# Feed-forward output projection: folding the two partition halves of the accumulator before the fp32r hi/lo split, with new hand-offs between ScalarE, GpSimd, VectorE and TensorE

A Trainium2 kernel in raw Bass, reviewed for correctness before it was run.

## The reference

~~~python
import numpy as np
import jax
import jax.numpy as jnp
def _softmax(x, axis=-1):
    return jax.nn.softmax(x, axis=axis)
def _gelu(x):
    return jax.nn.gelu(x, approximate=True)
def _silu(x):
    return jax.nn.silu(x)
def _sigmoid(x):
    return jax.nn.sigmoid(x)
def _layernorm(x, axis=-1, eps=1e-05):
    m = jnp.mean(x, axis=axis, keepdims=True)
    v = jnp.var(x, axis=axis, keepdims=True)
    return (x - m) / jnp.sqrt(v + eps)
def _scatter_add(tgt, idx, src, axis=0):
    return tgt.at[idx].add(src)
def _segment_sum(src, seg, n):
    return jax.ops.segment_sum(src, seg, n)
kernel_name = 'mk_seq_postln_d1_jaxref_r2_eba977'
def setup_inputs(seed: int=0):
    np.random.seed(seed)
    _w = jnp.asarray
    def _L0_attn_setup():
        import jax, jax.numpy as jnp
        import numpy as np
        D_MODEL = 512
        N_HEADS = 16
        NUM_PATTERN = 32
        HEAD_DIM = D_MODEL // N_HEADS
        def sparsemax(z):
            S = z.shape[-1]
            z_sorted = -jnp.sort(-z, axis=-1)
            cum = jnp.cumsum(z_sorted, axis=-1)
            k = jnp.arange(1, S + 1, dtype=z.dtype)
            support = 1.0 + k * z_sorted > cum
            k_sup = jnp.sum(support, axis=-1, keepdims=True)
            cum_sel = jnp.take_along_axis(cum, k_sup - 1, axis=-1)
            tau = (cum_sel - 1.0) / k_sup.astype(z.dtype)
            return jnp.maximum(z - tau, 0.0)
        key = jax.random.key(seed)
        ks = jax.random.split(key, 10)
        s = 1.0 / np.sqrt(D_MODEL)
        inp = {'query': jax.random.normal(ks[0], (8, 2048, D_MODEL), dtype=jnp.float32), 'key_param': jax.random.normal(ks[1], (1, NUM_PATTERN, D_MODEL), dtype=jnp.float32), 'Wq': jax.random.normal(ks[2], (D_MODEL, N_HEADS * HEAD_DIM), dtype=jnp.float32) * s, 'bq': jnp.zeros((N_HEADS * HEAD_DIM,), dtype=jnp.float32), 'Wk': jax.random.normal(ks[3], (D_MODEL, N_HEADS * HEAD_DIM), dtype=jnp.float32) * s, 'bk': jnp.zeros((N_HEADS * HEAD_DIM,), dtype=jnp.float32), 'Wv': jax.random.normal(ks[4], (N_HEADS * HEAD_DIM, N_HEADS * HEAD_DIM), dtype=jnp.float32) * s, 'bv': jnp.zeros((N_HEADS * HEAD_DIM,), dtype=jnp.float32), 'Wo': jax.random.normal(ks[5], (N_HEADS * HEAD_DIM, D_MODEL), dtype=jnp.float32) * s, 'bo': jnp.zeros((D_MODEL,), dtype=jnp.float32)}
        return inp
    _L0_attn_in = _L0_attn_setup()
    def _L0_ffn_setup():
        import jax, jax.numpy as jnp
        import numpy as np
        D_MODEL = 512
        M = 64
        INNER = 16
        key = jax.random.key(seed)
        ks = jax.random.split(key, 9)
        def init(k, shape, fan_in):
            bound = 1.0 / np.sqrt(fan_in)
            return jax.random.uniform(k, shape, jnp.float32, -bound, bound)
        x = jax.random.normal(ks[0], (16, 2048, D_MODEL), dtype=jnp.float32)
        Win = init(ks[1], (D_MODEL, M), D_MODEL)
        bin_ = init(ks[2], (M,), D_MODEL)
        W1 = init(ks[3], (M, INNER), 1)
        b1 = init(ks[4], (M, INNER), 1)
        W2 = init(ks[5], (M, INNER), INNER)
        b2 = init(ks[6], (M,), INNER)
        Wout = init(ks[7], (M, D_MODEL), M)
        bout = init(ks[8], (D_MODEL,), M)
        return {'x': x, 'Win': Win, 'bin_': bin_, 'W1': W1, 'b1': b1, 'W2': W2, 'b2': b2, 'Wout': Wout, 'bout': bout}
    _L0_ffn_in = _L0_ffn_setup()
    _d = {'L0_attn_query': _L0_attn_in['query'], 'L0_attn_key_param': _L0_attn_in['key_param'], 'L0_attn_Wq': _L0_attn_in['Wq'], 'L0_attn_bq': _L0_attn_in['bq'], 'L0_attn_Wk': _L0_attn_in['Wk'], 'L0_attn_bk': _L0_attn_in['bk'], 'L0_attn_Wv': _L0_attn_in['Wv'], 'L0_attn_bv': _L0_attn_in['bv'], 'L0_attn_Wo': _L0_attn_in['Wo'], 'L0_attn_bo': _L0_attn_in['bo'], 'L0_ffn_Win': _L0_ffn_in['Win'], 'L0_ffn_bin_': _L0_ffn_in['bin_'], 'L0_ffn_W1': _L0_ffn_in['W1'], 'L0_ffn_b1': _L0_ffn_in['b1'], 'L0_ffn_W2': _L0_ffn_in['W2'], 'L0_ffn_b2': _L0_ffn_in['b2'], 'L0_ffn_Wout': _L0_ffn_in['Wout'], 'L0_ffn_bout': _L0_ffn_in['bout']}
    _x0 = _d['L0_attn_query']
    _d['L0_attn_query'] = jax.random.normal(jax.random.fold_in(jax.random.key(seed), 1), (16, 1024, 512), dtype=_x0.dtype)
    del _x0
    return _d
def reference(L0_attn_query, L0_attn_key_param, L0_attn_Wq, L0_attn_bq, L0_attn_Wk, L0_attn_bk, L0_attn_Wv, L0_attn_bv, L0_attn_Wo, L0_attn_bo, L0_ffn_Win, L0_ffn_bin_, L0_ffn_W1, L0_ffn_b1, L0_ffn_W2, L0_ffn_b2, L0_ffn_Wout, L0_ffn_bout):
    def _L0_attn_ref(query, key_param, Wq, bq, Wk, bk, Wv, bv, Wo, bo):
        import jax, jax.numpy as jnp
        import numpy as np
        D_MODEL = 512
        N_HEADS = 16
        NUM_PATTERN = 32
        HEAD_DIM = D_MODEL // N_HEADS
        def sparsemax(z):
            S = z.shape[-1]
            z_sorted = -jnp.sort(-z, axis=-1)
            cum = jnp.cumsum(z_sorted, axis=-1)
            k = jnp.arange(1, S + 1, dtype=z.dtype)
            support = 1.0 + k * z_sorted > cum
            k_sup = jnp.sum(support, axis=-1, keepdims=True)
            cum_sel = jnp.take_along_axis(cum, k_sup - 1, axis=-1)
            tau = (cum_sel - 1.0) / k_sup.astype(z.dtype)
            return jnp.maximum(z - tau, 0.0)
        B, L, _ = query.shape
        S = key_param.shape[1]
        H, E = (N_HEADS, HEAD_DIM)
        D = HEAD_DIM
        k = jnp.broadcast_to(key_param, (B, S, D_MODEL))
        queries = (query @ Wq + bq).reshape(B, L, H, E)
        keys_flat = k @ Wk + bk
        values = (keys_flat @ Wv + bv).reshape(B, S, H, D)
        keys = keys_flat.reshape(B, S, H, E)
        scale = 1.0 / np.sqrt(E)
        scores = jnp.einsum('blhe,bshe->bhls', queries, keys)
        A = sparsemax(scale * scores)
        out = jnp.einsum('bhls,bshd->blhd', A, values)
        out = jnp.transpose(out, (0, 2, 1, 3)).reshape(B, L, H * D)
        return out @ Wo + bo
    def _L0_ffn_ref(x, Win, bin_, W1, b1, W2, b2, Wout, bout):
        import jax, jax.numpy as jnp
        import numpy as np
        D_MODEL = 512
        M = 64
        INNER = 16
        s = jnp.einsum('btd,dm->btm', x, Win) + bin_
        h = jax.nn.relu(s[..., None] * W1 + b1)
        g = jnp.einsum('btmh,mh->btm', h, W2) + b2
        out = jnp.einsum('btm,md->btd', g, Wout) + bout
        return out
    x = L0_attn_query
    x = _layernorm(x + _L0_attn_ref(x, L0_attn_key_param, L0_attn_Wq, L0_attn_bq, L0_attn_Wk, L0_attn_bk, L0_attn_Wv, L0_attn_bv, L0_attn_Wo, L0_attn_bo), axis=-1)
    x = _layernorm(x + _L0_ffn_ref(x, L0_ffn_Win, L0_ffn_bin_, L0_ffn_W1, L0_ffn_b1, L0_ffn_W2, L0_ffn_b2, L0_ffn_Wout, L0_ffn_bout), axis=-1)
    return x
_drawn_inputs = setup_inputs
def setup_inputs(seed=0):
    import zlib
    import numpy as np
    out = dict(_drawn_inputs(seed))
    spreads = {'L0_attn_bq': (0.0, 0.1),
     'L0_attn_bk': (0.0, 0.1),
     'L0_attn_bv': (0.0, 0.1),
     'L0_attn_bo': (0.0, 0.1)}
    factors = {'L0_ffn_bin_': 8.0}
    for name, (base, spread) in spreads.items():
        noise = np.random.default_rng([zlib.crc32(name.encode()), seed]).standard_normal(out[name].shape)
        drawn = base * np.exp(spread * noise) if base else spread * noise
        out[name] = jnp.asarray(drawn.astype(out[name].dtype))
    for name, factor in factors.items():
        out[name] = (out[name] * factor).astype(out[name].dtype)
    return out
~~~

## The kernel before

This version passed the check below.

Parts that the change does not touch are left out, as marked.

~~~python
from contextlib import ExitStack
import concourse.bass as bass
from concourse import mybir
F32 = mybir.dt.float32
F32R = mybir.dt.float32r
BF16 = mybir.dt.bfloat16
I32 = mybir.dt.int32
ALU = mybir.AluOpType
ACT = mybir.ActivationFunctionType
AX = mybir.AxisListType
P = 128
GROUP = 4
UNROLL = 16
LOWEST = -3.0e38
EPS = 1e-5
LAG_X = 0
LAG_SCORE = 1
LAG_SIDE = 2
LAG_STEP = 3
LAG_COUNT = 4
LAG_CHECK = 8
LAG_PROB = 9
LAG_G = 22
LAG_XB = 22
LAG_WO = 23
LAG_NORM1 = 24
LAG_Y = 25
LAG_YT = 26
LAG_S = 27
LAG_HINGE = 30
LAG_SPLIT = 34
LAG_OUT = 34
LAG_NORM2 = 35
LAG_FINAL = 36
LAG_BOUT = 27
FILL = 3
def build_kernel(nc, query, key_param, Wq, bq, Wk, bk, Wv, bv, Wo, bo,
                 Win, bin_, W1, b1, W2, b2, Wout, bout, out):
    B, L, D = query.shape
    S = key_param.shape[1]
    M, INNER = W1.shape
    HD = Wq.shape[1]
    E = 32
    H = HD // E
    C = D // P
    TILES = B * L // P
    KH = M * INNER // P
    HPC = P // S
    SCALE = 1.0 / float(E) ** 0.5
    TOP = 8
    assert D == HD == H * S == 512 and E == S == 32 and M * 2 == P and TILES % UNROLL == 0
    HALF = L // H
# ... lines 53 to 56 left out
    with ExitStack() as ctx:
        def sb(name, shape, dt=F32):
            return ctx.enter_context(nc.sbuf_tensor(name, shape, dt))
        def sem(name):
            return ctx.enter_context(nc.semaphore(name))
        XR, YR, OR, UR, HR = 4, 16, 4, 8, 2
        GR, STAGES = 2, 2
# ... lines 64 to 88 left out
        sum1 = sb("sum1", [P, 2])
        minus_mean1 = sb("minus_mean1", [P, 2])
        shift_sq1 = sb("shift_sq1", [P, 2])
        var1 = sb("var1", [P, 2])
        ve1 = sb("ve1", [P, 1])
        rstd1 = sb("rstd1", [P, 2])
        shift1 = sb("shift1", [P, 2])
        y_sb = sb("y_sb", [P, YR, D])
        yT = sb("yT", [P, C, P])
        s_sb = sb("s_sb", [P, 2, GROUP * P])
        hinge = sb("hinge", [P, HR, GROUP * P])
        acc = sb("acc", [P, GROUP * P])
        acc_lo = sb("acc_lo", [P, GROUP * P], F32R)
        acc_hi = sb("acc_hi", [P, GROUP * P], F32R)
        sum2 = sb("sum2", [P, 2])
        minus_mean2 = sb("minus_mean2", [P, 2])
        shift_sq2 = sb("shift_sq2", [P, 2])
        var2 = sb("var2", [P, 2])
        ve2 = sb("ve2", [P, 1])
        rstd2 = sb("rstd2", [P, 2])
        shift2 = sb("shift2", [P, 2])
        o_sb = sb("o_sb", [P, OR, D])
        A_hi = sb("A_hi", [P, C, D], F32R)
        A_lo = sb("A_lo", [P, C, D], F32R)
        G_sb = sb("G_sb", [P, GR, C, D])
        V_rep, VT_rep = G_sb[:, 0].rearrange("p c n -> p (c n)"), G_sb[:, 1, 0, :]
        G_dram = nc.dram_tensor("G_of_heads", [H, P, C * D], F32, kind="Internal").ap()
# ... lines 116 to 127 left out
        b2c = sb("b2c", [P, 1])
        ident = sb("ident", [P, P])
        go_on = sb("go_on", [P, H, TOP])
        rank_inv = sb("rank_inv", [P, S])
        minus_half = sb("minus_half", [P, 1])
        eps = sb("eps", [P, 1])
        per_row = sb("per_row", [P, 1])
        per_row_sq = sb("per_row_sq", [P, 1])
        rest = cum[:].rearrange("p h k -> p (h k)").rearrange("p (a s) -> p a s", s=S)
        ranked = top8[:].rearrange("p h k -> p (h k)").rearrange("p (a s) -> p a s", s=S)
        ones_s = sb("ones_s", [P, S])
        tau_some = sb("tau_some", [P, HPC])
        last_hi, last_lo = A_hi[:, 0, :], A_lo[:, 0, :]
        Wk_sb, Wv_sb, Wq_sb, Wo_sb = (y_sb[:, n * C:(n + 1) * C, :] for n in range(4))
        WqT = u_flat[:, 0:C * D].rearrange("p (c n) -> p c n", c=C)
        kp_sb, c_full, bv_row = (
            hinge[0:S, 0, :], hinge[0:1, 1, :], s_sb[0:1, 1, :])
        Wout_sb = s_sb[:, 0, :]
        K_blk = acc[:].rearrange("p (c n) -> p c n", c=C)
        bk_c = sb("bk_c", [P, C])
        bq_c = sb("bq_c", [P, C])
        kpT = o_sb[:, 0, 0:C * S].rearrange("p (c n) -> p c n", c=C)
        keysT4 = o_sb[:, 1, :].rearrange("p (c n) -> p c n", c=C)
        banks = [ctx.enter_context(nc.psum_tensor(f"bank{i}", [P, 512], F32)) for i in range(8)]
        xT_ps, z_ps, uT_ps, o_ps, ys_ps, f_ps = (
# ... lines 153 to 165 left out
        s_u, s_uT, s_p, s_o = sem("s_u"), sem("s_uT"), sem("s_p"), sem("s_o")
        s_V, s_Vc = sem("s_V"), sem("s_Vc")
        s_vT, s_vTc, s_Gmm, s_Gev = sem("s_vT"), sem("s_vTc"), sem("s_Gmm"), sem("s_Gev")
        s_Gst = [sem(f"s_Gst{r}") for r in range(STAGES)]
        s_G = [sem(f"s_G{r}") for r in range(GR)]
        s_xr = [sem(f"s_xr{i}") for i in range(YR)]
        s_r1, s_mean1, s_var1, s_ve1, s_rstd1, s_shift1 = (
            sem("s_r1"), sem("s_mean1"), sem("s_var1"), sem("s_ve1"), sem("s_rstd1"), sem("s_shift1"))
        s_yb = sem("s_yb")
        s_y, s_yT, s_yTc, s_s = sem("s_y"), sem("s_yT"), sem("s_yTc"), sem("s_s")
        s_sc = sem("s_sc")
        s_hinge, s_acc = sem("s_hinge"), sem("s_acc")
        s_acchi, s_acclo = sem("s_acchi"), sem("s_acclo")
        s_f, s_r2, s_mean2, s_var2 = sem("s_f"), sem("s_r2"), sem("s_mean2"), sem("s_var2")
        s_foldc, s_folds = sem("s_foldc"), sem("s_folds")
        s_ve2, s_rstd2, s_shift2, s_final = sem("s_ve2"), sem("s_rstd2"), sem("s_shift2"), sem("s_final")
        s_const, s_wload, s_smm, s_sev, s_ready = (
            sem("s_const"), sem("s_wload"), sem("s_smm"), sem("s_sev"), sem("s_ready"))
        s_wkeys, s_wq = sem("s_wkeys"), sem("s_wq")
        s_zero, s_blk, s_c = sem("s_zero"), sem("s_blk"), sem("s_c")
        block = ctx.enter_context(nc.Block())
        SLOTS = TILES + FILL * UNROLL
        def slots(eng, slot):
            for turn in range(SLOTS // UNROLL):
                for j in range(UNROLL):
# ... lines 191 to 197 left out
        LAST = TILES - GROUP
        ALONE_S = TILES - LAG_YT
        ALONE_F = TILES + UNROLL - LAG_OUT
        def s_place(i):
            return xT_ps if i >= ALONE_S else ys_ps
        def f_place(i):
            return uT_ps if i >= ALONE_F and i % 2 else f_ps
        def hinges(turn, j, half):
            n = turn * UNROLL + j - LAG_HINGE
            lead, q = n - n % GROUP, n % GROUP
            if 0 <= lead < LAST:
                return [(lead, 2 * q + half)]
            if lead == LAST and 2 * q < GROUP:
                return [(lead, 4 * q + 2 * half), (lead, 4 * q + 2 * half + 1)]
            return []
        def split_lead(turn, j):
            n = turn * UNROLL + j - LAG_SPLIT
            if n == LAST - 2:
                return LAST
            return n if 0 <= n < LAST and n % GROUP == 0 else None
        def split_of(lead):
            return (last_hi, last_lo) if lead == LAST else (acc_hi[:], acc_lo[:])
        def so_far(turn, j, lag):
            n = turn * UNROLL + j - lag + 1
            return min(max(n, 0), TILES) if isinstance(n, int) else n
        def pair_place(turn, i):
            return (turn + i // UNROLL) % 2 * (H * C * P)
        def turns_of(turn, j, lag, ring):
            return turn * (UNROLL // ring) + (j - lag) // ring
        def batches(turn, j, half):
            lead = j - LAG_PROB
            if lead % GROUP < 2 and in_range(turn, j, LAG_PROB):
                yield lead - lead % GROUP, 2 * (lead % GROUP) + half
        def u_of(i):
# ... lines 232 to 236 left out
        PIECES = H * C
        FIRST_UNIT = 5
# ... lines 239 to 241 left out
        def piece(k):
            return k // (HPC * C), k // HPC % C, k % HPC
        def group_of(turn, i):
            return turn * (UNROLL // GROUP) + i // GROUP
        KEY_LOADS, Q_LOADS, WLOADS = 3, 2, 17
        FILLS = 12 + S
        CONSTS = FILLS + 4
        @block.sync
        def _(sp):
# ... lines 251 to 274 left out
            for n, (dst, src) in enumerate(loads):
# ... lines 276 to 278 left out
                s_load = s_wkeys if n < KEY_LOADS else s_wq if n < KEY_LOADS + Q_LOADS else s_wload
                sp.dma_start(dst, src, allow_slow_non_contiguous=True).then_inc(s_load, 16)
            assert len(loads) == KEY_LOADS + Q_LOADS + WLOADS
            LAG_STORE = LAG_FINAL + 2
# ... lines 283 to 330 left out
            for r in range(OR):
                sp.wait_ge(s_store[r], 32 * (TILES // OR))
        @block.gpsimd
        def _(pool):
            nc.gpsimd.memset(b2c[:], 0.0).then_inc(s_zero, 1)
            nc.gpsimd.memset(ident[:], 0.0).then_inc(s_const, 1)
            nc.gpsimd.memset(go_on[:], 1.0).then_inc(s_const, 1)
            nc.gpsimd.memset(ones_s[:], 1.0).then_inc(s_const, 1)
            nc.gpsimd.memset(K_blk, 0.0).then_inc(s_const, 1)
            nc.gpsimd.memset(bias_rows[:].bitcast(F32), 0.0).then_inc(s_const, 1)
            nc.gpsimd.memset(pick_c[:].bitcast(F32), 0.0).then_inc(s_const, 1)
            nc.gpsimd.memset(ones_row, 1.0).then_inc(s_const, 1)
            nc.gpsimd.memset(minus_half[:], -0.5).then_inc(s_const, 1)
            nc.gpsimd.memset(eps[:], EPS).then_inc(s_const, 1)
            nc.gpsimd.memset(per_row[:], -1.0 / D).then_inc(s_const, 1)
            nc.gpsimd.memset(per_row_sq[:], -1.0 / D ** 1.5).then_inc(s_const, 1)
            for k in range(S):
                nc.gpsimd.memset(rank_inv[:, k:k + 1], 1.0 / (k + 1)).then_inc(s_const, 1)
            nc.gpsimd.memset(ones_col[:], 1.0).then_inc(s_const, 1)
            pool.wait_ge(s_const, FILLS)
            nc.gpsimd.memset(go_on[:, :, 0:1], 0.0).then_inc(s_const, 1)
            for n, row in enumerate((0, E)):
                pool.wait_ge(s_const, FILLS + 1 + n)
                nc.gpsimd.memset(pick_c[row:row + 1, :].bitcast(F32), 1.0).then_inc(s_const, 1)
            pool.wait_ge(s_const, FILLS + 3)
            nc.gpsimd.affine_select(out=ident[:], in_=ident[:], compare_op=ALU.not_equal, fill=1.0,
                                    base=0, pattern=[[-1, P]], channel_multiplier=1).then_inc(s_const, 1)
            pool.wait_ge(s_wload, 16 * WLOADS)
            pool.wait_ge(s_const, CONSTS)
            def mean(t0, par, s_rows, total, s_mean, minus_mean, shift_sq, s_shift):
                if not isinstance(t0, int) or t0 >= 3:
                    pool.wait_ge(s_shift, t0 - 2)
                pool.wait_ge(s_rows, t0)
                nc.gpsimd.tensor_tensor(shift_sq[:, par:par + 1], total[:, par:par + 1], per_row_sq[:],
                                        ALU.mult).then_inc(s_mean, 1)
                nc.gpsimd.tensor_tensor(minus_mean[:, par:par + 1], total[:, par:par + 1], per_row[:],
                                        ALU.mult).then_inc(s_mean, 1)
            def norm(t0, par, s_var, var, s_ve, ve, s_mean, minus_mean, s_rstd, rstd, s_shift, shift, s_used):
                if not isinstance(t0, int) or t0 >= 2:
                    pool.wait_ge(s_rstd, t0 - 1)
                pool.wait_ge(s_var, t0)
                nc.gpsimd.tensor_tensor(ve[:], var[:, par:par + 1], eps[:], ALU.add).then_inc(s_ve, 1)
                if not isinstance(t0, int) or t0 >= 3:
                    pool.wait_ge(s_used, t0 - 2)
                    pool.wait_ge(s_shift, t0 - 2)
                pool.wait_ge(s_ve, t0)
                nc.gpsimd.tensor_tensor(rstd[:, par:par + 1], ve[:], minus_half[:], ALU.pow).then_inc(s_rstd, 1)
                pool.wait_ge(s_mean, 2 * t0)
                pool.wait_ge(s_rstd, t0)
                nc.gpsimd.tensor_tensor(shift[:, par:par + 1], minus_mean[:, par:par + 1], rstd[:, par:par + 1],
                                        ALU.mult).then_inc(s_shift, 1)
            def fold(s_in, t1, row, s_out):
                halves = by_head(row[:]).rearrange("p h (a s) -> p h a s", a=2)
                pool.wait_ge(s_in, t1)
                nc.gpsimd.tensor_tensor(halves[:, :, 0, :], halves[:, :, 0, :], halves[:, :, 1, :],
                                        ALU.add).then_inc(s_out, 1)
            def slot(turn, j):
                base = turn * UNROLL
                if in_range(turn, j, LAG_Y):
                    i = j - LAG_Y
                    norm(base + i + 1, i % 2, s_var1, var1, s_ve1, ve1, s_mean1, minus_mean1, s_rstd1, rstd1,
                         s_shift1, shift1, s_y)
                if in_range(turn, j, LAG_FINAL):
                    i = j - LAG_FINAL
                    norm(base + i + 1, i % 2, s_var2, var2, s_ve2, ve2, s_mean2, minus_mean2, s_rstd2, rstd2,
                         s_shift2, shift2, s_final)
                lead = split_lead(turn, j)
                if lead is not None and lead != LAST:
                    pool.wait_ge(s_acchi, lead // GROUP + 1)
                    nc.gpsimd.tensor_tensor(acc_lo[:], acc[:], acc_hi[:].bitcast(F32),
                                            ALU.subtract).then_inc(s_acclo, 1)
                if in_range(turn, j, LAG_BOUT):
                    i = j - LAG_BOUT
                    pool.wait_ge(s_yT, base + i + 1)
                    nc.gpsimd.tensor_tensor(y_sb[:, i % YR, :], y_sb[:, i % YR, :], bout_bc[:],
                                            ALU.add).then_inc(s_yb, 1)
                if in_range(turn, j, LAG_NORM1):
                    i = j - LAG_NORM1
                    mean(base + i + 1, i % 2, s_r1, sum1, s_mean1, minus_mean1, shift_sq1, s_shift1)
                if in_range(turn, j, LAG_NORM2):
                    i = j - LAG_NORM2
                    mean(base + i + 1, i % 2, s_r2, sum2, s_mean2, minus_mean2, shift_sq2, s_shift2)
                if in_range(turn, j, LAG_STEP) and pool_steps(turn, j):
                    i = j - LAG_STEP
                    pool.wait_ge(s_step2, base + i + 1)
                    if not isinstance(base, int) or base + i >= UR:
                        pool.wait_ge(s_uT, base + (i - i % GROUP) - UR + GROUP)
                    nc.gpsimd.tensor_tensor(u_of(i), by_head(u_raw[:, i % 2, :]), spread(step[:]),
                                            ALU.add).then_inc(s_u, 1)
                if in_range(turn, j, LAG_SIDE):
                    i = j - LAG_SIDE
# ... lines 422 to 424 left out
        STEPS = ([("kpT", c) for c in range(C)] + [("keysT", c) for c in range(C)]
# ... lines 426 to 431 left out
        def _(pe):
            pe.wait_ge(s_wkeys, 16 * KEY_LOADS)
            pe.wait_ge(s_const, CONSTS)
            for n, (name, c) in enumerate(STEPS):
                ps = step_bank(n)
                if n >= 8:
                    pe.wait_ge(s_sev, done("c") if n == len(STEPS) - 1 else n - 7)
                here = slice(c * P, (c + 1) * P)
                if name == "kpT":
# ... lines 441 to 463 left out
                mm.then_inc(s_smm, 1)
            def three_pass(ps, hi, lo, w_hi, w_lo, start):
                for c in range(C):
                    nc.tensor.matmul(ps[:], hi[:, c, :], w_hi[:, c, :], start=start and c == 0, stop=False)
# ... lines 468 to 470 left out
            def probabilities(turn, j, half):
                for lead, b in batches(turn, j, half):
                    base = turn * UNROLL
                    if b == 0:
                        pe.wait_ge(s_checked, group_of(turn, lead) + 1)
                    if not isinstance(turn, int) or base + lead + b >= 1:
                        pe.wait_ge(s_p, base + lead + b)
# ... lines 478 to 482 left out
            def slot(turn, j):
                base = turn * UNROLL
                if in_range(turn, j, LAG_SCORE):
# ... lines 486 to 494 left out
                    nc.tensor.matmul(z[:], pick_c[:], bias_rows[:], start=True, stop=False)
                    three_pass(z, xT_hi, xT_lo, A_hi, A_lo, start=False).then_inc(s_score, 1)
                lead = j - LAG_CHECK
                if lead % GROUP == 0 and in_range(turn, j, LAG_CHECK):
                    pe.wait_ge(s_differs, group_of(turn, lead) + 1)
                    if not isinstance(turn, int) or base + lead > 0:
                        pe.wait_ge(s_p, base + lead)
                    nc.tensor.matmul(uT_ps[0:1, 0:GROUP], ones_col[:], differs[:], start=True,
                                     stop=True).then_inc(s_opens, 1)
                if in_range(turn, j, LAG_X):
                    i = j - LAG_X
# ... lines 506 to 539 left out
                if in_range(turn, j, LAG_YT):
# ... lines 541 to 543 left out
                    if base + i == ALONE_S:
                        pe.wait_ge(s_xhi, TILES)
                        pe.wait_ge(s_xlo, TILES)
                    elif base + i > ALONE_S:
                        pe.wait_ge(s_sc, 4 * (base + i))
                    for c in range(C):
                        for t in range(2):
                            tokens = slice(t * HALF, (t + 1) * HALF)
                            mm = nc.tensor.matmul(s_ps[t * M:(t + 1) * M, 0:HALF], Win_sb[:, c, :],
                                                  yT[:, c, tokens], start=(c == 0), stop=(c == C - 1))
                    mm.then_inc(s_s, 1)
                probabilities(turn, j, 1)
                if in_range(turn, j, LAG_OUT):
                    i = j - LAG_OUT
                    if i % GROUP == 0:
                        pe.wait_ge(s_acclo, group_of(turn, i) + 1)
                        if isinstance(turn, int) and base + i == 0:
                            pe.wait_ge(s_ready, C + 2)
                    if not isinstance(turn, int) or base + i >= 1:
                        pe.wait_ge(s_r2, base + i - 1 if base + i > ALONE_F else base + i)
                    if base + i == ALONE_F + 1:
                        pe.wait_ge(s_p, TILES)
                    here = slice(i % GROUP * P, (i % GROUP + 1) * P)
                    f, (hi, lo) = f_place(base + i), split_of(base + i - i % GROUP)
                    nc.tensor.matmul(f[:], hi[:, here], Wout_hi[:], start=True, stop=False)
                    nc.tensor.matmul(f[:], hi[:, here], Wout_lo[:], start=False, stop=False)
                    nc.tensor.matmul(f[:], lo[:, here], Wout_hi[:], start=False, stop=True).then_inc(s_f, 1)
                if turn == 0 and j in (1, 2):
                    if j == 1:
                        pe.wait_ge(s_wload, 16 * WLOADS)
                    for d in range(2 * j - 2, 2 * j):
                        nc.tensor.matmul(G_ps[1][:], keysT4[:, d, :], Wv_sb[:, d, :], start=(d == 0), stop=False)
                    if j == 2:
                        nc.tensor.matmul(G_ps[1][:], ones_row, bv_row, start=False, stop=True).then_inc(s_V, 1)
                if turn == 0 and j in (3, 4):
                    if j == 3:
                        pe.wait_ge(s_Vc, 1)
                    for h in range((j - 3) * H // 2, (j - 2) * H // 2):
                        mm = nc.tensor.matmul(G_ps[0][:, h * S:(h + 1) * S],
# ... lines 583 to 585 left out
                for k in pieces(turn, j):
# ... lines 587 to 594 left out
                    nc.tensor.matmul(G_ps[a][:], VT_rep[rows, heads * P:(heads + 1) * P], Wo_sb[rows, c, :],
                                     start=not with_bo, stop=True).then_inc(s_Gmm, 1)
            slots(pe, slot)
        @block.scalar
        def _(act):
            for n, (name, c) in enumerate(STEPS):
                ps = step_bank(n)
                act.wait_ge(s_smm, n + 1)
                if name == "kpT":
                    nc.scalar.copy(kpT[:, c, :], ps[:, 0:S]).then_inc(s_sev, 1)
                elif name == "keysT":
                    nc.scalar.activation(keysT4[:, c, :].rearrange("p (a s) -> p a s", a=HPC),
                                         ps[:, 0:S].unsqueeze(1).broadcast_to([P, HPC, S]), ACT.Identity,
                                         bias=bk_c[:, c:c + 1]).then_inc(s_sev, 1)
                elif name == "WqT":
                    nc.scalar.copy(WqT[:, c, :], ps[:]).then_inc(s_sev, 1)
                elif name == "c":
                    nc.scalar.mul(c_full, ps[0:1, :], SCALE).then_inc(s_sev, 1)
                else:
                    nc.scalar.mul(A_hi[:, c, :], ps[:], SCALE).then_inc(s_sev, 1)
            def probabilities(turn, j, half):
                for lead, b in batches(turn, j, half):
# ... lines 617 to 645 left out
            def slot(turn, j):
                base = turn * UNROLL
                if in_range(turn, j, LAG_S):
# ... lines 649 to 651 left out
                    if not isinstance(turn, int) or base + i >= 2 * GROUP:
                        act.wait_ge(s_hinge, (group_of(turn, i) - 1) * KH)
                    s_ps = s_place(base + i)
                    for t in range(2):
                        for half in (slice(0, M), slice(M, P)):
                            rows = slice(t * M, (t + 1) * M)
                            nc.scalar.activation(s_sb[half, par, q * P + t * HALF:q * P + (t + 1) * HALF],
                                                 s_ps[rows, 0:HALF], ACT.Identity,
                                                 bias=bin_sb[rows, :]).then_inc(s_sc, 1)
                lead = split_lead(turn, j)
                if lead is not None:
                    act.wait_ge(s_acc, (lead // GROUP + 1) * KH)
                    if 0 < lead < LAST:
                        act.wait_ge(s_f, lead)
                    nc.scalar.copy(split_of(lead)[0], acc[:]).then_inc(s_acchi, 1)
                if in_range(turn, j, LAG_COUNT):
                    i = j - LAG_COUNT
                    act.wait_ge(s_u, base + i + 1)
                    if (not isinstance(turn, int) or base + i >= UR) and i % GROUP == 0:
                        act.wait_ge(s_differs, group_of(turn, i) - 1)
                    if not isinstance(turn, int) or base + i >= 1:
                        act.wait_ge(s_count2, base + i)
                    for s_var, lag in ((s_var1, LAG_NORM1), (s_var2, LAG_NORM2)):
                        squares = so_far(turn, j - 1, lag)
                        if not isinstance(turn, int) or squares > 0:
                            act.wait_ge(s_var, squares)
                    nc.scalar.activation(by_head(unread[:]), u_of(i), ACT.Sign,
# ... lines 679 to 681 left out
                    act.wait_ge(s_shift2, base + i + 1)
                    if not isinstance(turn, int) or base + i >= OR:
                        act.wait_ge(s_store[i % OR], 32 * turns_of(turn, j, LAG_FINAL, OR))
                    nc.scalar.activation(o_sb[:, i % OR, :], y_sb[:, i % YR, :], ACT.Identity,
                                         bias=shift2[:, i % 2:i % 2 + 1], scale=rstd2[:, i % 2:i % 2 + 1]
                                         ).then_inc(s_final, 1)
                if in_range(turn, j, LAG_Y) and not vector_finishes(turn):
                    i = j - LAG_Y
                    act.wait_ge(s_shift1, base + i + 1)
                    nc.scalar.activation(y_sb[:, i % YR, :], y_sb[:, i % YR, :], ACT.Identity,
                                         bias=shift1[:, i % 2:i % 2 + 1], scale=rstd1[:, i % 2:i % 2 + 1]
                                         ).then_inc(s_y, 1)
                if in_range(turn, j, LAG_X):
                    i = j - LAG_X
                    act.wait_ge(s_xT, base + i + 1)
                    if not isinstance(turn, int) or base + i >= 1:
                        act.wait_ge(s_score, base + i)
                    nc.scalar.copy(xT_hi[:].rearrange("p c n -> p (c n)"), xT_ps[:]).then_inc(s_xhi, 1)
                if in_range(turn, j, LAG_YT) and not vector_finishes(turn):
                    i = j - LAG_YT
                    act.wait_ge(s_yT, base + i + 1)
                    if not isinstance(turn, int) or base + i >= 1:
                        act.wait_ge(s_s, base + i)
                    nc.scalar.copy(yT[:].rearrange("p c n -> p (c n)"), ys_ps[:]).then_inc(s_yTc, 1)
                probabilities(turn, j, 0)
                if in_range(turn, j, LAG_SIDE):
# ... lines 708 to 712 left out
                    if (not isinstance(turn, int) or base + i >= UR) and i % GROUP == 0:
                        act.wait_ge(s_differs, group_of(turn, i) - 1)
                    nc.scalar.activation(side[:], u_raw[:, i % 2, :], ACT.Sign,
                                         accum_out=count1[:, i % UR:i % UR + 1]).then_inc(s_side, 1)
# ... lines 717 to 731 left out
                if turn == 0 and j == 4:
                    act.wait_ge(s_vT, 2)
                    nc.scalar.copy(VT_rep, G_ps[0][:]).then_inc(s_vTc, 1)
                for k in pieces(turn, j):
                    act.wait_ge(s_Gmm, k + 1)
                    if k % HPC == 0 and k >= HPC * STAGES:
                        act.wait_ge(s_Gst[k // HPC % STAGES], 16 * HPC * (k // HPC // STAGES))
                    nc.scalar.copy(y_sb[:, k % (HPC * STAGES), :], G_ps[k % HPC][:]).then_inc(s_Gev, 1)
            slots(act, slot)
        @block.vector
        def _(dve):
# ... lines 743 to 752 left out
            nc.vector.tensor_tensor(bias_rows[E:E + 1, :], c_full, bias_rows[0:1, :].bitcast(F32),
                                    ALU.subtract).then_inc(s_c, 1)
            for c in range(C):
                dve.wait_ge(s_sev, done("c") + c + 1)
                nc.vector.scalar_tensor_tensor(A_lo[:, c, :], step_bank(done("c") + c)[:], SCALE,
                                               A_hi[:, c, :].bitcast(F32), ALU.mult, ALU.subtract).then_inc(s_ready, 1)
            def sort_tile(par, q):
                with dve.Fori(0, H // HPC) as quarter:
# ... lines 761 to 792 left out
            def slot(turn, j):
# ... lines 794 to 804 left out
                if in_range(turn, j, LAG_STEP):
                    t1 = base + (j - LAG_STEP) + 1
                    dve.wait_ge(s_foldc, t1)
                    nc.vector.tensor_reduce(sum_side[:], lower_half(side), AX.X, ALU.add).then_inc(s_sumc, 1)
                    dve.wait_ge(s_folds, t1)
                    nc.vector.tensor_reduce(sum_above[:], lower_half(above), AX.X, ALU.add).then_inc(s_sums, 1)
                    dve.wait_ge(s_sumc, t1)
                    nc.vector.tensor_scalar(twice[:], sum_side[:], float(S), 2.0, ALU.add, ALU.max).then_inc(s_twice, 1)
                if in_range(turn, j, LAG_NORM1):
                    i = j - LAG_NORM1
                    residual(base + i + 1, o_ps[i % 2], s_o, y_sb[:, i % YR, :], s_xr[i % YR],
                             32 * (turns_of(turn, j, LAG_NORM1, YR) + 1), y_sb[:, i % YR, :],
                             sum1[:, i % 2:i % 2 + 1], s_mean1, s_r1)
                if in_range(turn, j, LAG_STEP):
                    t1 = base + (j - LAG_STEP) + 1
                    dve.wait_ge(s_twice, t1)
                    nc.vector.reciprocal(twice_inv[:], twice[:]).then_inc(s_inv, 1)
                if split_lead(turn, j) == LAST:
                    dve.wait_ge(s_acchi, TILES // GROUP)
                    nc.vector.tensor_tensor(last_lo, acc[:], last_hi.bitcast(F32), ALU.subtract).then_inc(s_acclo, 1)
                if in_range(turn, j, LAG_YT) and vector_finishes(turn):
                    i = j - LAG_YT
                    dve.wait_ge(s_yT, base + i + 1)
                    dve.wait_ge(s_s, base + i)
                    dve.wait_ge(s_yTc, base + i)
                    nc.vector.tensor_copy(yT[:].rearrange("p c n -> p (c n)"), ys_ps[:]).then_inc(s_yTc, 1)
                if in_range(turn, j, LAG_NORM2):
                    i = j - LAG_NORM2
                    residual(base + i + 1, f_place(base + i), s_f, y_sb[:, i % YR, :], s_yb, base + i + 1,
                             y_sb[:, i % YR, :], sum2[:, i % 2:i % 2 + 1], s_mean2, s_r2)
                if in_range(turn, j, LAG_FINAL) and vector_finishes(turn):
                    i = j - LAG_FINAL
# ... lines 837 to 839 left out
                    nc.vector.tensor_scalar(o_sb[:, i % OR, :], y_sb[:, i % YR, :], rstd2[:, i % 2:i % 2 + 1],
                                            shift2[:, i % 2:i % 2 + 1], ALU.mult, ALU.add).then_inc(s_final, 1)
                if in_range(turn, j, LAG_Y) and vector_finishes(turn):
                    i = j - LAG_Y
                    dve.wait_ge(s_y, base + i)
                    dve.wait_ge(s_shift1, base + i + 1)
                    nc.vector.tensor_scalar(y_sb[:, i % YR, :], y_sb[:, i % YR, :], rstd1[:, i % 2:i % 2 + 1],
                                            shift1[:, i % 2:i % 2 + 1], ALU.mult, ALU.add).then_inc(s_y, 1)
                if in_range(turn, j, LAG_STEP):
                    t1 = base + (j - LAG_STEP) + 1
# ... lines 850 to 855 left out
                if in_range(turn, j, LAG_STEP):
                    i = j - LAG_STEP
                    dve.wait_ge(s_step, base + i + 1)
                    if pool_steps(turn, j):
                        nc.vector.tensor_scalar(step[:], step[:], -2.0, None, ALU.mult).then_inc(s_step2, 1)
                    else:
                        if not isinstance(base, int) or base + i >= UR:
                            dve.wait_ge(s_uT, base + (i - i % GROUP) - UR + GROUP)
                        nc.vector.scalar_tensor_tensor(u_of(i), spread(step[:]), -2.0, by_head(u_raw[:, i % 2, :]),
                                                       ALU.mult, ALU.add).then_inc(s_u, 1)
                if in_range(turn, j, LAG_SCORE) and not isinstance(turn, int):
                    dve.wait_ge(s_score, base + (j - LAG_SCORE) + 1)
# ... lines 868 to 874 left out
                if turn == 0 and j == 1:
                    dve.wait_ge(s_wload, 16 * WLOADS)
                    nc.vector.tensor_copy(Wout_hi[:], Wout_sb).then_inc(s_ready, 1)
                    dve.wait_ge(s_ready, C + 1)
                    nc.vector.tensor_tensor(Wout_lo[:], Wout_sb, Wout_hi[:].bitcast(F32), ALU.subtract).then_inc(s_ready, 1)
                if checks:
                    g = group_of(turn, lead)
# ... lines 882 to 900 left out
                if in_range(turn, j, LAG_SCORE):
                    i = j - LAG_SCORE
                    dve.wait_ge(s_top, base + i + 1)
                    nc.vector.tensor_tensor_scan(cum[:].rearrange("p h k -> p (h k)"),
                                                 go_on[:].rearrange("p h k -> p (h k)"),
                                                 top8[:].rearrange("p h k -> p (h k)"), 0.0,
                                                 ALU.mult, ALU.add).then_inc(s_cum, 1)
                hinge_step(turn, j, 0)
                if in_range(turn, j, LAG_SCORE):
# ... lines 910 to 914 left out
                if in_range(turn, j, LAG_SCORE):
                    i = j - LAG_SCORE
                    dve.wait_ge(s_cand, base + i + 1)
                    nc.vector.tensor_reduce(tau[:], cum[:], AX.X, ALU.max).then_inc(s_tau, 1)
                    dve.wait_ge(s_tau, base + i + 1)
                    if not isinstance(base, int) or base + i >= 2:
                        dve.wait_ge(s_u, base + i - 1)
                    nc.vector.tensor_tensor(by_head(u_raw[:, i % 2, :]), by_head(z_ps[i % 2][:]),
                                            spread(tau[:]), ALU.subtract).then_inc(s_u1, 1)
            def hinge_step(turn, j, half):
                for lead, k in hinges(turn, j, half):
                    g = lead // GROUP
                    dve.wait_ge(s_hinge, g * KH + k + 1)
                    if k == 0:
                        if lead > 0:
                            dve.wait_ge(s_acclo, g)
                        nc.vector.tensor_scalar(acc[:], hinge[:, k % HR, :], w2c[:, k:k + 1], b2c[:],
                                                ALU.mult, ALU.add).then_inc(s_acc, 1)
                    else:
                        dve.wait_ge(s_acc, g * KH + k)
                        nc.vector.scalar_tensor_tensor(acc[:], hinge[:, k % HR, :], w2c[:, k:k + 1],
                                                       acc[:], ALU.mult, ALU.add).then_inc(s_acc, 1)
            slots(dve, slot)
_INS = ['query', 'key_param', 'Wq', 'bq', 'Wk', 'bk', 'Wv', 'bv', 'Wo', 'bo']
_FFN = ['Win', 'bin_', 'W1', 'b1', 'W2', 'b2', 'Wout', 'bout']
_NAMES = ['L0_attn_' + n for n in _INS] + ['L0_ffn_' + n for n in _FFN]
_OUTS = [((16, 1024, 512), 'float32')]
def kernel(**inputs):
# ... lines 943 to 948 left out
    for name in _NAMES:
        a = _np.ascontiguousarray(inputs[name])
        arrays[f"in_{name}_dram"] = a
        args.append(nc.dram_tensor(f"in_{name}_dram", a.shape, _mybir.dt.from_np(a.dtype), kind="ExternalInput").ap())
    for i, (shape, dtype) in enumerate(_OUTS):
        dt = _mybir.dt.from_np(_np.dtype(dtype))
        args.append(nc.dram_tensor(f"out_{i}_dram", shape, dt, kind="ExternalOutput").ap())
# ... lines 956 to 960 left out
~~~

## The change

The accumulator `acc` holds two partial sums per hidden channel, one in partitions 0-63 and one in 64-127. The change adds the halves first, then packs the fp32r high part into partitions 0-63 of one operand and the remainder into 64-127. Because Wout is repeated over both halves, two matmuls against `Wout_hi` and `Wout_lo` replace three per tile, and the low-by-low product is included as well. `acc` is also released earlier, once the folded sum exists.

~~~diff
--- before.py
+++ after.py
@@ -97,10 +97,10 @@
         yT = sb("yT", [P, C, P])
         s_sb = sb("s_sb", [P, 2, GROUP * P])
         hinge = sb("hinge", [P, HR, GROUP * P])
         acc = sb("acc", [P, GROUP * P])
-        acc_lo = sb("acc_lo", [P, GROUP * P], F32R)
-        acc_hi = sb("acc_hi", [P, GROUP * P], F32R)
+        both = sb("both", [P, GROUP * P])
+        split = sb("split", [P, GROUP * P], F32R)
         sum2 = sb("sum2", [P, 2])
         minus_mean2 = sb("minus_mean2", [P, 2])
         shift_sq2 = sb("shift_sq2", [P, 2])
         var2 = sb("var2", [P, 2])
@@ -136,9 +136,9 @@
         rest = cum[:].rearrange("p h k -> p (h k)").rearrange("p (a s) -> p a s", s=S)
         ranked = top8[:].rearrange("p h k -> p (h k)").rearrange("p (a s) -> p a s", s=S)
         ones_s = sb("ones_s", [P, S])
         tau_some = sb("tau_some", [P, HPC])
-        last_hi, last_lo = A_hi[:, 0, :], A_lo[:, 0, :]
+        last_split = A_hi[:, 0, :]
         Wk_sb, Wv_sb, Wq_sb, Wo_sb = (y_sb[:, n * C:(n + 1) * C, :] for n in range(4))
         WqT = u_flat[:, 0:C * D].rearrange("p (c n) -> p c n", c=C)
         kp_sb, c_full, bv_row = (
             hinge[0:S, 0, :], hinge[0:1, 1, :], s_sb[0:1, 1, :])
@@ -174,9 +174,9 @@
         s_yb = sem("s_yb")
         s_y, s_yT, s_yTc, s_s = sem("s_y"), sem("s_yT"), sem("s_yTc"), sem("s_s")
         s_sc = sem("s_sc")
         s_hinge, s_acc = sem("s_hinge"), sem("s_acc")
-        s_acchi, s_acclo = sem("s_acchi"), sem("s_acclo")
+        s_upper, s_both, s_hi, s_lo = sem("s_upper"), sem("s_both"), sem("s_hi"), sem("s_lo")
         s_f, s_r2, s_mean2, s_var2 = sem("s_f"), sem("s_r2"), sem("s_mean2"), sem("s_var2")
         s_foldc, s_folds = sem("s_foldc"), sem("s_folds")
         s_ve2, s_rstd2, s_shift2, s_final = sem("s_ve2"), sem("s_rstd2"), sem("s_shift2"), sem("s_final")
         s_const, s_wload, s_smm, s_sev, s_ready = (
@@ -215,9 +215,9 @@
             if n == LAST - 2:
                 return LAST
             return n if 0 <= n < LAST and n % GROUP == 0 else None
         def split_of(lead):
-            return (last_hi, last_lo) if lead == LAST else (acc_hi[:], acc_lo[:])
+            return last_split if lead == LAST else split[:]
         def so_far(turn, j, lag):
             n = turn * UNROLL + j - lag + 1
             return min(max(n, 0), TILES) if isinstance(n, int) else n
         def pair_place(turn, i):
@@ -395,11 +395,13 @@
                     norm(base + i + 1, i % 2, s_var2, var2, s_ve2, ve2, s_mean2, minus_mean2, s_rstd2, rstd2,
                          s_shift2, shift2, s_final)
                 lead = split_lead(turn, j)
                 if lead is not None and lead != LAST:
-                    pool.wait_ge(s_acchi, lead // GROUP + 1)
-                    nc.gpsimd.tensor_tensor(acc_lo[:], acc[:], acc_hi[:].bitcast(F32),
-                                            ALU.subtract).then_inc(s_acclo, 1)
+                    pool.wait_ge(s_upper, lead // GROUP + 1)
+                    nc.gpsimd.tensor_tensor(both[0:M, :], acc[0:M, :], both[0:M, :], ALU.add).then_inc(s_both, 1)
+                    pool.wait_ge(s_hi, lead // GROUP + 1)
+                    nc.gpsimd.tensor_tensor(split[M:P, :], both[0:M, :], split[0:M, :].bitcast(F32),
+                                            ALU.subtract).then_inc(s_lo, 1)
                 if in_range(turn, j, LAG_BOUT):
                     i = j - LAG_BOUT
                     pool.wait_ge(s_yT, base + i + 1)
                     nc.gpsimd.tensor_tensor(y_sb[:, i % YR, :], y_sb[:, i % YR, :], bout_bc[:],
@@ -555,20 +557,19 @@
                 probabilities(turn, j, 1)
                 if in_range(turn, j, LAG_OUT):
                     i = j - LAG_OUT
                     if i % GROUP == 0:
-                        pe.wait_ge(s_acclo, group_of(turn, i) + 1)
+                        pe.wait_ge(s_lo, group_of(turn, i) + 1)
                         if isinstance(turn, int) and base + i == 0:
                             pe.wait_ge(s_ready, C + 2)
                     if not isinstance(turn, int) or base + i >= 1:
                         pe.wait_ge(s_r2, base + i - 1 if base + i > ALONE_F else base + i)
                     if base + i == ALONE_F + 1:
                         pe.wait_ge(s_p, TILES)
                     here = slice(i % GROUP * P, (i % GROUP + 1) * P)
-                    f, (hi, lo) = f_place(base + i), split_of(base + i - i % GROUP)
-                    nc.tensor.matmul(f[:], hi[:, here], Wout_hi[:], start=True, stop=False)
-                    nc.tensor.matmul(f[:], hi[:, here], Wout_lo[:], start=False, stop=False)
-                    nc.tensor.matmul(f[:], lo[:, here], Wout_hi[:], start=False, stop=True).then_inc(s_f, 1)
+                    f, parts = f_place(base + i), split_of(base + i - i % GROUP)
+                    nc.tensor.matmul(f[:], parts[:, here], Wout_hi[:], start=True, stop=False)
+                    nc.tensor.matmul(f[:], parts[:, here], Wout_lo[:], start=False, stop=True).then_inc(s_f, 1)
                 if turn == 0 and j in (1, 2):
                     if j == 1:
                         pe.wait_ge(s_wload, 16 * WLOADS)
                     for d in range(2 * j - 2, 2 * j):
@@ -660,11 +661,11 @@
                                                  bias=bin_sb[rows, :]).then_inc(s_sc, 1)
                 lead = split_lead(turn, j)
                 if lead is not None:
                     act.wait_ge(s_acc, (lead // GROUP + 1) * KH)
-                    if 0 < lead < LAST:
-                        act.wait_ge(s_f, lead)
-                    nc.scalar.copy(split_of(lead)[0], acc[:]).then_inc(s_acchi, 1)
+                    if lead > 0:
+                        act.wait_ge(s_lo, lead // GROUP)
+                    nc.scalar.copy(both[0:M, :], acc[M:P, :]).then_inc(s_upper, 1)
                 if in_range(turn, j, LAG_COUNT):
                     i = j - LAG_COUNT
                     act.wait_ge(s_u, base + i + 1)
                     if (not isinstance(turn, int) or base + i >= UR) and i % GROUP == 0:
@@ -690,8 +691,14 @@
                     act.wait_ge(s_shift1, base + i + 1)
                     nc.scalar.activation(y_sb[:, i % YR, :], y_sb[:, i % YR, :], ACT.Identity,
                                          bias=shift1[:, i % 2:i % 2 + 1], scale=rstd1[:, i % 2:i % 2 + 1]
                                          ).then_inc(s_y, 1)
+                lead = split_lead(turn, j)
+                if lead is not None:
+                    act.wait_ge(s_both, lead // GROUP + 1)
+                    if 0 < lead < LAST:
+                        act.wait_ge(s_f, lead)
+                    nc.scalar.copy(split_of(lead)[0:M, :], both[0:M, :]).then_inc(s_hi, 1)
                 if in_range(turn, j, LAG_X):
                     i = j - LAG_X
                     act.wait_ge(s_xT, base + i + 1)
                     if not isinstance(turn, int) or base + i >= 1:
@@ -819,10 +826,13 @@
                     t1 = base + (j - LAG_STEP) + 1
                     dve.wait_ge(s_twice, t1)
                     nc.vector.reciprocal(twice_inv[:], twice[:]).then_inc(s_inv, 1)
                 if split_lead(turn, j) == LAST:
-                    dve.wait_ge(s_acchi, TILES // GROUP)
-                    nc.vector.tensor_tensor(last_lo, acc[:], last_hi.bitcast(F32), ALU.subtract).then_inc(s_acclo, 1)
+                    dve.wait_ge(s_upper, TILES // GROUP)
+                    nc.vector.tensor_tensor(both[0:M, :], acc[0:M, :], both[0:M, :], ALU.add).then_inc(s_both, 1)
+                    dve.wait_ge(s_hi, TILES // GROUP)
+                    nc.vector.tensor_tensor(last_split[M:P, :], both[0:M, :], last_split[0:M, :].bitcast(F32),
+                                            ALU.subtract).then_inc(s_lo, 1)
                 if in_range(turn, j, LAG_YT) and vector_finishes(turn):
                     i = j - LAG_YT
                     dve.wait_ge(s_yT, base + i + 1)
                     dve.wait_ge(s_s, base + i)
@@ -926,9 +936,9 @@
                     g = lead // GROUP
                     dve.wait_ge(s_hinge, g * KH + k + 1)
                     if k == 0:
                         if lead > 0:
-                            dve.wait_ge(s_acclo, g)
+                            dve.wait_ge(s_both, g)
                         nc.vector.tensor_scalar(acc[:], hinge[:, k % HR, :], w2c[:, k:k + 1], b2c[:],
                                                 ALU.mult, ALU.add).then_inc(s_acc, 1)
                     else:
                         dve.wait_ge(s_acc, g * KH + k)
~~~

## The check

The check is the build for the chip, then a run in the instruction-level simulator with its race detector on. The run must end, and the outputs must be finite and agree with the reference within bounds. The ways it can end:

A. it passes
B. a data race: two accesses to the same memory (SBUF, PSUM or DRAM) that nothing orders, a PSUM bank conflict among them
C. a semaphore race: a wait that different increments can meet, or an increment or clear that is not ordered with a wait and can change what the wait sees
D. deadlock or hang: instructions wait on each other for ever, whether the build finds the cycle, the simulator stops, or the run times out
E. NaN or inf turns up in an output or on the way
F. wrong values: finite, but they differ from the reference by more than the check allows
G. a read of memory that was never written or still holds another tile's data, or an access out of bounds
H. the build refuses the kernel: no space, an operand or instruction that the hardware rules do not allow, or a check of the builder such as low-precision accumulation
I. the chip stops the program with an error

## The review, before the run

Constants: TILES = 128, GROUP = 4, LAST = 124, KH = 8, M = 64, 32 groups.

**Algebra.** `s_sb` is written to both halves from the same channel rows, so partition p carries channel p % 64. The old contraction over 128 partitions already needed Wout on both halves. `b2c` is cleared whole; its load is not shown, but the old 128-row sum was right only if b2 entered once, and the fold keeps that. With hi in rows 0-63 and lo in rows 64-127, the two matmuls give (hi+lo)·(Wh+Wl). `start=True` sits on the first and `stop=True` with `s_f` on the second, so `s_f` still rises once per tile.

**`acc`.** DVE writes it. ACT waits `s_acc` at (g+1)·8 and copies `acc[M:P, :]`. Pool waits `s_upper` and reads `acc[0:M, :]`. The next k = 0 hinge waits `s_both` at g, which follows both reads. Nothing reads `acc` later, so the early release is sound.

**`both`.** ACT writes it (`s_upper`), Pool adds in place (`s_both`), ACT reads it (`s_hi`), and Pool reads it again before `s_lo`. The next ACT write waits `s_lo` at lead//GROUP. Pool's second read of its own result is ordered through ACT's `s_both` wait and Pool's `s_hi` wait, so it does not rest on Pool program order. Rows 64-127 are never read.

**`split`.** ACT waits `s_f` at lead before rewriting rows 0-63, so all tiles of the previous group have been multiplied. Pool's write to rows 64-127 follows `s_hi` and inherits that order. PE waits `s_lo`, which covers both writers. The last group goes to `A_hi[:, 0, :]`; its last score read is at slot 128 and the write at slot 156, as in the old version. PE may still be reading `split` then, but that is different memory.

**Counts.** Every split adds one to each of `s_upper`, `s_both`, `s_hi` and `s_lo`. Groups 0-30 use Pool for the add and subtract; group 31 uses DVE. `s_both` and `s_lo` therefore have two incrementing engines. DVE's increments follow `s_upper` at 32, which follows ACT's `s_lo` wait at 31, so Pool is finished. No wait can be met by the wrong one.

**Deadlock.** A normal split is in slot lead+34. ACT issues `s_upper`, passes COUNT, FINAL and Y, then waits `s_both`. COUNT needs `s_u` from the previous slot. FINAL and Y need shifts, and Pool runs both `norm` calls before its split. Pool then waits `s_hi` before `mean` and the later folds; nothing ACT needs ahead of `s_hi` comes from those. `s_f` at lead comes from PE slot lead+33. In the same slot DVE's k = 0 hinge step waits only for `s_hinge` and `s_both`.

For LAST, hinges finish in slot 155 and the split is in slot 156. DVE waits `s_upper`, adds, then waits `s_hi`. ACT's path to `s_hi` needs nothing later in that DVE slot. Slot 158 returns None, so there is no second split.

**Operands.** The two-input instructions read `acc[0:M]` with `both[0:M]`, or `both[0:M]` with `split[0:M]`. All start in quadrant 0, so the different-quadrant hazard on the Trainium skill's "VectorE: DVE Perf Modes" page does not arise. ACT already moves between partition halves when writing `s_sb`, and DVE already writes `bias_rows[E:E+1, :]` from row 0. fp32r outputs from Pool and the bitcast form were in use before. SBUF size is unchanged; two semaphores are added.

**Least trusted place.** Pool's `split[M:P, :]` subtract reads partitions 0-63 and writes 64-127. No visible GpSimd instruction shifted partitions before. The skill's "GPSIMD Engine Reference" speaks of each core working on its native 16 partitions, but states no ban on a different output start, and 64 rows from partition 64 fit. A build refusal is the main residual risk.

**Numerics.** Adding the halves in fp32 costs one rounding, and the product is at least as accurate as before.

Chances: A 82%, B 4%, C 1%, D 3%, E 0.5%, F 3%, G 1%, H 5%, I 0.5%.

Forecast: A.

## The result

The version failed with a data race.

~~~text
RaceCondition: Serialization hazard (Pool instruction with Q7 core 0 writing SBUF partitions 64-79 then Pool instruction with Q7 core 4 writing SBUF partitions 64-79): the earlier instruction is Pool instruction #197 and engine Pool is only synchronized with Pool instructions through #196 when the current instruction issues; two Q7 cores both reading, or both writing, the same 16 SBUF partitions at the same time can corrupt data and hang the Pool engine (seen on trn2 hardware). Make the Pool engine wait for the earlier instruction's completion before it issues the current one.
Earlier instruction:
I-1817 :  PL TensorTensor wait:S[s_hi]>=1 out=[dt.float32r@split_set+32768:[[512, 64], [1, 512]]] in=[dt.float32@both_set:[[512, 64], [1, 512]], dt.float32@split_set:[[512, 64], [1, 512]]] op=AluOpType.subtract  update:S[s_lo]++1
Current instruction:
I-1819 :  PL TensorTensor wait:S[s_yT]>=8 out=[dt.float32@y_sb_set+3584:[[8192, 128], [1, 512]]] in=[dt.float32@y_sb_set+3584:[[8192, 128], [1, 512]], dt.float32@bout_bc_set:[[512, 128], [1, 512]]] op=AluOpType.add  update:S[s_yb]++1
~~~

## The repair

A later version passed the same check. Against the failing version:

~~~diff
--- before.py
+++ after.py
@@ -395,18 +395,19 @@
                     norm(base + i + 1, i % 2, s_var2, var2, s_ve2, ve2, s_mean2, minus_mean2, s_rstd2, rstd2,
                          s_shift2, shift2, s_final)
                 lead = split_lead(turn, j)
                 if lead is not None and lead != LAST:
                     pool.wait_ge(s_upper, lead // GROUP + 1)
                     nc.gpsimd.tensor_tensor(both[0:M, :], acc[0:M, :], both[0:M, :], ALU.add).then_inc(s_both, 1)
                     pool.wait_ge(s_hi, lead // GROUP + 1)
                     nc.gpsimd.tensor_tensor(split[M:P, :], both[0:M, :], split[0:M, :].bitcast(F32),
                                             ALU.subtract).then_inc(s_lo, 1)
+                    pool.wait_ge(s_lo, lead // GROUP + 1)
                 if in_range(turn, j, LAG_BOUT):
                     i = j - LAG_BOUT
                     pool.wait_ge(s_yT, base + i + 1)
                     nc.gpsimd.tensor_tensor(y_sb[:, i % YR, :], y_sb[:, i % YR, :], bout_bc[:],
                                             ALU.add).then_inc(s_yb, 1)
                 if in_range(turn, j, LAG_NORM1):
                     i = j - LAG_NORM1
                     mean(base + i + 1, i % 2, s_r1, sum1, s_mean1, minus_mean1, shift_sq1, s_shift1)
                 if in_range(turn, j, LAG_NORM2):
~~~

## Why

**The fault.** The new Pool subtract reads partitions 0-63 and writes partitions 64-127:

`nc.gpsimd.tensor_tensor(split[M:P, :], both[0:M, :], split[0:M, :].bitcast(F32), ALU.subtract).then_inc(s_lo, 1)`

The tool's message attributes the writing of partitions 64-79 in this instruction to Q7 core 0. An ordinary 128-partition Pool instruction has core 4 write those partitions. The old subtract covered `acc_lo[:]`, `acc[:]` and `acc_hi[:]` from partition 0 over all 128 rows. Every core then stayed on its own sixteen partitions, and back-to-back Pool instructions did not meet.

After the subtract, the next Pool instruction in the slot is the `LAG_BOUT` add on `y_sb[:, i % YR, :]`. It covers 128 partitions and waits only for `s_yT`. The message places the pair. The subtract waits for `s_hi` at 1, so it is lead 0, which falls in slot 0 + 34 = 34. The add in that slot is for tile 34 - 27 = 7, which gives `s_yT` at 8 and an offset of 7 · 512 = 3584 in `y_sb`. Both figures are printed. This is the first time the new subtract runs.

The Trainium skill's "GPSIMD Engine Reference" says that consecutive Pool instructions are no barrier between the Q7 cores: a core goes on as soon as its own share is done. With 64 rows at sixteen to a core, counted from core 0, cores 4-7 have no rows in the subtract. Core 4 can therefore start the add and write partitions 64-79 of `y_sb` while core 0 is still writing partitions 64-79 of `split`. The two buffers share no byte. The checker's rule counts groups of sixteen partitions, not addresses.

The message says Pool is synchronised through #196 and that the earlier instruction is #197. Directly before the subtract in code order is the add into `both`. Its completion reaches Pool again through `s_both`, ScalarE and `s_hi`. So the side before the subtract was ordered, and only the side after it was open. `s_lo` was waited on by TensorE and, before the next group, by ScalarE, but not by Pool before the add.

The trouble is not confined to group 0. Pool does the subtract for leads 0, 4, ..., 120, which is 31 groups. The add for tile lead + 7 follows in the same slot, and 120 + 7 = 127 is still a valid tile.

**The repair.** It adds one line, `pool.wait_ge(s_lo, lead // GROUP + 1)`, straight after the subtract. The subtract itself raises `s_lo` to that value, so the wait can always be met. Pool now issues the `y_sb` add only once the subtract has completed on all eight cores. This is a real ordering, so it cures the hazard and does not merely silence the check. The version with the line passed.

The other lines in the repair's diff are context. The last group needs nothing, because VectorE does its add and subtract.

**What is not settled.** The message does not say by what rule core 0 is given these rows. The input's start at partition 0 and the row count both fit. How often the two writes would overlap in time is not shown either.

## On a chip

Yes, by the tool's own words: two Q7 cores both writing the same sixteen partitions at once can corrupt data and hang the Pool engine, and it marks this as seen on trn2 hardware. This rests on the message and on the skill's statement that consecutive Pool instructions do not synchronise the cores. This kernel is not shown running on a chip.

## The review in hindsight

The review named the right line as least trusted, but closed it with "64 rows from partition 64 fit. A build refusal is the main residual risk." Legality was the only question asked there. It did not ask what the shifted output meant for the neighbouring Pool instructions, and it gave B 4%.

Half of the rule it needed was already in its hands. On `both` it noted that the order "does not rest on Pool program order", but it applied that only to a buffer that both instructions name.

Splitting the subtract over the cores by its input rows gives core 0 with inputs at 0-15 and outputs at 64-79. Reading on to the next Pool instruction shows the `y_sb` add, 128 partitions wide, waiting only for `s_yT`. Core 4 is idle in the subtract and free to start it. That core 0 does write the shifted rows, and that two cores clash over partitions in different tensors, is known from the tool message. That nothing orders the subtract before the add could be read from the code.

## What to carry to other kernels

When a GpSimd instruction's output starts at another partition than its inputs, work out which Q7 core reads and which writes each sixteen partitions. Then look at the Pool instructions before and after it, whatever tensors they touch. If another core there writes partitions that this one writes, reads partitions that this one reads, or one reads what the other wrote, Pool needs a wait that shows the earlier instruction complete, or an explicit drain, between the two: program order does not order the cores, and a wait on some other engine's progress helps only if it follows from that completion.
